# A change to a kernel

A Trainium2 kernel in raw Bass. Each change is traced through the code before it is run; then its result is given, and at the end why.

## The inputs

From the reference program:

~~~python
kernel_name = 'mk_dlrm_tower_d1_rec_r8_5c25bf'
~~~

The reference program's inputs, by name, type and shape:

~~~text
dense_ctx: float32 [1024, 16]
ids: int32 [1024, 39]
tbl_0: float32 [12500, 16]
tbl_1: float32 [1250, 16]
tbl_2: float32 [1000, 16]
tbl_3: float32 [12500, 16]
tbl_4: float32 [12500, 16]
tbl_5: float32 [12500, 16]
tbl_6: float32 [125000, 16]
tbl_7: float32 [125000, 16]
tbl_8: float32 [125000, 16]
tbl_9: float32 [125000, 16]
tbl_10: float32 [1250, 16]
tbl_11: float32 [125000, 16]
tbl_12: float32 [1000, 16]
tbl_13: float32 [1000, 16]
tbl_14: float32 [125000, 16]
tbl_15: float32 [1000, 16]
tbl_16: float32 [1250, 16]
tbl_17: float32 [125000, 16]
tbl_18: float32 [12500, 16]
tbl_19: float32 [12500, 16]
tbl_20: float32 [1000, 16]
tbl_21: float32 [1000, 16]
tbl_22: float32 [125000, 16]
tbl_23: float32 [1250, 16]
tbl_24: float32 [1000, 16]
tbl_25: float32 [1250, 16]
tbl_26: float32 [1250, 16]
tbl_27: float32 [125000, 16]
tbl_28: float32 [12500, 16]
tbl_29: float32 [1250, 16]
tbl_30: float32 [125000, 16]
tbl_31: float32 [1000, 16]
tbl_32: float32 [12500, 16]
tbl_33: float32 [1000, 16]
tbl_34: float32 [1000, 16]
tbl_35: float32 [12500, 16]
tbl_36: float32 [125000, 16]
tbl_37: float32 [1250, 16]
tbl_38: float32 [1250, 16]
W_top1: float32 [400, 512]
b_top1: float32 [512]
W_top2: float32 [512, 256]
b_top2: float32 [256]
W_top3: float32 [256, 1]
L0_rec_f0: float32 [1521, 128]
L0_rec_f1: float32 [4992, 128]
L0_rec_f2: float32 [4992, 128]
~~~

## The kernel

This version passes the check below. Parts that the changes do not touch are left out, as marked.

~~~python
from contextlib import ExitStack
import numpy as np
import concourse.bass as bass
from concourse import mybir
F32 = mybir.dt.float32
F32R = mybir.dt.float32r
U32 = mybir.dt.uint32
ALU = mybir.AluOpType
ACT = mybir.ActivationFunctionType
AX_X = mybir.AxisListType.X
P = 128
B, F, D, G = 1024, 39, 16, 128
H1, H2 = 512, 256
DENSE = 16
ROWS3 = 96
TB = P // D
TILES = 4
GCOLS = TILES * P
BATCH = P
GROUPS = BATCH * D // GCOLS
STEPS = GROUPS * TILES
NBATCH = B // BATCH
NGROUP = GROUPS * NBATCH
SHIFTS = F // 2 + 1
SPT = P // F
KT = -(-SHIFTS // SPT)
KR = SPT * F
FX = F + 1
CYCLIC = KR + KT - 1
FB = 4
BANKS = -(-F // FB)
TOP_LOADS = 16 * 8
DENSE_BANKS = (4, 5)
W1_PIECES = tuple(range(0, F * G, 512))
W1_BANKS = (0, 1, 2, 3)
RING = 5
ACT_BANKS = (0, 3, 5, 7)
NA = len(ACT_BANKS)
DVE_BANKS = tuple(q for q in range(BANKS) if q not in ACT_BANKS)
MACS = sum(min(FB, F - FB * q) for q in DVE_BANKS)
CHAINS = 2
TERMS = NA * FB
W1_CHUNKS = 3
S3_BANK, X1_BANK, FIRST_BANK = 5, 6, 7
R3_AT = 320
SPLIT = (1, 2, 3)
NS = len(SPLIT)
FIRST_AT = (0, 0)
FIRST_MOVES = (1, 2, 3, 5)
SCALARS, STORE_SCALARS = (0, 1), (0, 4)
S3_AT = 5
X2_HIGH, X2_LOW = 0, 1
SPLIT_SCALARS = (0, 5)
PRODUCTS = ((0, 2), (0, 4), (1, 2), (1, 7), (2, 3), (2, 5), (2, 7))
HIGHS = ((0, 6), (1, 4), (1, 8))
LOWS = ((0, 7), (1, 5), (1, 9))
CIN1 = ((0, 6), (1, 1), (1, 8), (2, 6), (2, 9), (3, 2), (3, 4))
STORE_X1, SPLIT_X1 = (3, 4), (3, 5)
CIN3 = (7, 8, 9)
L1_BANKS = ((6, 0, 1, 2), (3, 4, 0, 1))
L2_BANKS = ((6, 2), (3, 4))
L3_BANKS = (7, 2)
SAMPLES = P // GROUPS
FOUR = P // SAMPLES
FETCHES = -(-F // FOUR)
AHEAD = 3
TREE = (8, 4, 2)
def layout_constants():
    mask = (np.arange(P)[:, None] // D == np.arange(TB)[None, :]).astype(np.float32)
    return mask, np.eye(P, dtype=np.float32)
def grouped_ids(ids, sizes):
    padded = np.zeros((B, FETCHES * FOUR), ids.dtype)
    padded[:, :F] = ids
    base = np.zeros(FETCHES * FOUR, np.uint32)
    base[1:F] = np.cumsum(sizes)[:F - 1]
    grouped = padded.reshape(NBATCH, GROUPS, SAMPLES, FETCHES, FOUR).transpose(0, 4, 2, 1, 3)
    base = np.broadcast_to(base.reshape(FETCHES, FOUR).T[:, None, None, :], (FOUR, SAMPLES, GROUPS, FETCHES))
    return grouped.reshape(NBATCH, P, GROUPS * FETCHES), base.reshape(P, GROUPS * FETCHES)
def pair_rows():
    k, i, f = np.ogrid[:KT, :SPT, :F]
    g, h = (f - KT * i) % F, (f + k) % F
    apart = KT * i + k + 0 * f
    return g * F + h, h * F + g, apart
def cin_tower(nc, dense_ctx, ids, first_row, tables, w_top1, b_top1, w_top2, b_top2, w_top3,
              w0_pair, w0_mirror, f1, f2, c_mask, c_eye, rows, out):
    with ExitStack() as ctx:
        def sb(name, shape, dt=F32):
            return ctx.enter_context(nc.sbuf_tensor(name, shape, dt))
        def sem(name):
            return ctx.enter_context(nc.semaphore(name))
        w1_high = sb("w1_high", [P, F * G], F32R)
        w1_low = sb("w1_low", [P, F * G], F32R)
        w2 = sb("w2", [P, F, G])
        w0 = sb("w0", [KR, KT, G])
        w0_high = sb("w0_high", [KR, NS, G], F32R)
        w0_low = sb("w0_low", [KR, NS, G], F32R)
        mask = sb("mask", [P, TB])
        eye = sb("eye", [P, P])
        ids_now = sb("ids_now", [P, GROUPS * FETCHES], U32)
        x0_in = sb("x0_in", [P, 2, FETCHES, D])
        ids_base = sb("ids_base", [P, GROUPS * FETCHES], U32)
        row_at = sb("row_at", [P, GROUPS * FETCHES], U32)
        x0_cols = sb("x0_cols", [CYCLIC, BATCH * D])
        x0_first = sb("x0_first", [KR, 2, GCOLS])
        prods = sb("prods", [P, KT, GCOLS])
        prods_high = sb("prods_high", [KR, NS, GCOLS], F32R)
        prods_low = sb("prods_low", [KR, NS, GCOLS], F32R)
        x1_high = sb("x1_high", [P, 2, GCOLS], F32R)
        x1_low = sb("x1_low", [P, 2, GCOLS], F32R)
        x0_scal = sb("x0_scal", [P, 2, TILES, F])
        x0_hl = sb("x0_hl", [P, 2, TILES, F], F32R)
        x0_diag = sb("x0_diag", [P, 2, 2, TILES, TB, FX], F32R)
        terms = sb("terms", [P, 2, TERMS, G])
        x2 = sb("x2", [P, 2, G])
        x2_high = sb("x2_high", [P, G], F32R)
        x2_low = sb("x2_low", [P, G], F32R)
        s3 = sb("s3", [P, FX, BATCH])
        r1 = sb("r1", [P, B])
        r2 = sb("r2", [P, B])
        r3 = sb("r3", [P, B])
        wt1 = sb("wt1", [P, 3, H1])
        wt1_dense = sb("wt1_dense", [ROWS3, H1])
        wt1_stack = sb("wt1_stack", [ROWS3, H1], F32R)
        wt2 = sb("wt2", [P, H1 // P, H2])
        wt3 = sb("wt3", [P, H2 // P])
        bt1 = sb("bt1", [P, H1 // P])
        bt2 = sb("bt2", [P, H2 // P])
        dense_rows = sb("dense_rows", [P, NBATCH, ROWS3])
        dense_t = sb("dense_t", [ROWS3, B], F32R)
        w1_raw = s3[:, :, :].rearrange("p f b -> p (f b)")[:, 0:F * G]
        terms_flat = terms[:, :, :, :].rearrange("p a t g -> p (a t g)")
        w0_a, w0_b = (terms_flat[0:KR, i * KT * G:(i + 1) * KT * G] for i in range(2))
        h1 = terms_flat[:, 0:2 * H1 // P * 512].rearrange("p (h c n) -> p h c n", h=2, c=H1 // P)
        h2 = prods[:, 0:2 * H2 // P, :].rearrange("p (h c) n -> p h c n", h=2)
        y_row = x0_cols[0:1, 0:B]
        ps = ctx.enter_context(nc.psum_tensor("ps", [P, 8, 512], F32))
        s_ids = sem("ids_loaded")
        s_const = sem("constants_loaded")
        s_w1 = [sem(f"w1_loaded{c}") for c in range(W1_CHUNKS)]
        s_w0 = sem("w0_loaded")
        s_w2 = sem("w2_loaded")
        s_top = sem("mlp_weights_loaded")
# ... lines 143 to 149 left out
        s_w0s = sem("w0_folded")
        s_w0h = sem("w0_high_ready")
        s_w0l = sem("w0_low_ready")
        s_row = sem("rows_numbered")
        s_load = sem("x0_cols_loaded")
        s_put = sem("rows_put_by_table")
        s_first = [sem(f"first_factor_moved{i}") for i in range(2)]
        s_second = [sem(f"second_factor_moved{k}") for k in range(1, KT)]
        s_prod = sem("products_ready")
        s_high = sem("product_highs_ready")
        s_low = sem("product_lows_ready")
        s_cin1 = sem("x1_chunks_summed")
        s_x1h = sem("x1_high_ready")
        s_x1l = sem("x1_low_ready")
        s_r1 = sem("r1_ready")
        s_st = sem("scalars_turned")
        s_scal = sem("scalars_stored")
        s_sch = sem("scalar_highs_ready")
        s_scl = sem("scalar_lows_ready")
# ... lines 169 to 195 left out
        def banks_before(kind, n):
            t, q = divmod(n, BANKS)
            return t * len(kind) + sum(1 for k in kind if k < q)
        def macs_before(n):
            t, q = divmod(n, BANKS)
            return t * MACS + sum(min(FB, F - FB * k) for k in DVE_BANKS if k < q)
        def put(queue, bt, j):
            queue.wait_ge(s_gather[j % 2], (bt * (GROUPS // 2) + j // 2 + 1) * (16 * FETCHES))
            queue.dma_start(rows[j % GROUPS].rearrange("(n p) d -> p n d", p=P), x0_in[:, j % 2, :, :]).then_inc(s_put, 16)
        def load_cols(queue, gf, j):
            g = j % GROUPS
            queue.wait_ge(s_put, gf * 16 + 16)
            source = rows[g].rearrange("(f b) d -> f (b d)", b=SAMPLES)
            for i in range(SPT + 1):
                n = min(F, CYCLIC - i * F)
                queue.dma_start(x0_cols[i * F:i * F + n, g * GCOLS:(g + 1) * GCOLS], source[0:n, :]).then_inc(s_load, 16)
        def move_first(queue, j):
            at = j % GROUPS * GCOLS
            for i in range(SPT):
                row = -KT * i % F
                queue.dma_start(x0_first[i * F:(i + 1) * F, j % 2, :], x0_cols[row:row + F, at:at + GCOLS]) \
                    .then_inc(s_first[j % 2], 16)
        def move_second(queue, k, j):
            at = j % GROUPS * GCOLS
            queue.dma_start(prods[0:KR, k, :], x0_cols[k:k + KR, at:at + GCOLS]).then_inc(s_second[k - 1], 16)
        def prologue_then_batches(eng, step, prologue, tail):
            prologue()
            for u in range(2):
                step(0, u, False)
            for bt in range(NBATCH - 1):
                for u in range(2, STEPS + 2):
                    step(bt, u, False)
            for u in range(2, STEPS):
                step(NBATCH - 1, u, True)
            tail(NBATCH - 1)
        block = ctx.enter_context(nc.Block())
        @block.sync
        def _(sp):
# ... lines 234 to 244 left out
            def load_ids(bt):
                sp.wait_ge(s_row, bt)
                sp.dma_start(ids_now[:, :], ids[bt].bitcast(U32)).then_inc(s_ids, 16)
            def load_late():
                sp.dma_start(w2[:, :, :], f2.rearrange("(f g) m -> g f m", g=G)).then_inc(s_w2, 16)
                sp.dma_start(wt1[:, :, :], w_top1[0:3 * P, :].rearrange("(k p) n -> p k n", p=P)).then_inc(s_top, 16)
                for i in range(3):
                    sp.dma_start(wt1_dense[32 * i:32 * i + DENSE, :], w_top1[3 * P:3 * P + DENSE, :]).then_inc(s_top, 16)
                sp.dma_start(wt2[:, :, :], w_top2.rearrange("(k p) n -> p k n", p=P)).then_inc(s_top, 16)
                sp.dma_start(wt3[:, :], w_top3[:, :]).then_inc(s_top, 16)
                sp.dma_start(bt1[:, :], b_top1[:, :]).then_inc(s_top, 16)
                sp.dma_start(bt2[:, :], b_top2[:, :]).then_inc(s_top, 16)
            def put_diag(j):
                for b in range(TB):
                    at = slice(b * D, (b + 1) * D)
                    sp.dma_start(x0_diag[at, j % 2, :, :, b, 0:F].bitcast(F32), x0_hl[at, :, :, :].bitcast(F32)) \
                        .then_inc(s_diag[j % 2], 16)
            def move_diag(gf, j):
                sp.wait_ge(s_scl, gf + 1)
                sp.wait_ge(s_s3, gf * TILES - TILES + CREDIT_S3)
                put_diag(j)
            def move_seconds(gf, j):
                for k in range(1, KT):
                    sp.wait_ge(s_cin1, gf * KT - KT + k + 1)
                    move_second(sp, k, j)
            def next_cols(gf, j):
                sp.wait_ge(s_load, gf * (16 * (SPT + 1)) + 16 * (SPT + 1))
                move_first(sp, j)
            def feed(bt, j, more=True):
                gf = bt * GROUPS + j
                if more:
                    put(sp, bt, j + 1)
                    load_cols(sp, gf + 1, j + 1)
                    next_cols(gf + 1, j + 1)
                move_diag(gf, j)
                if more:
                    move_seconds(gf + 1, j + 1)
            load_ids(1)
            put(sp, 0, 0)
            load_cols(sp, 0, 0)
            sp.wait_ge(s_load, 16 * (SPT + 1))
            for k in FIRST_MOVES:
                move_second(sp, k, 0)
            next_cols(1, 1)
            move_seconds(1, 1)
            sp.wait_ge(s_ones, 2)
            sp.wait_ge(s_scl, 1)
            put_diag(0)
            load_late()
            for j in range(1, GROUPS + 1):
                feed(0, j)
            for bt in range(1, NBATCH - 1):
                load_ids(bt + 1)
                for j in range(1, GROUPS + 1):
                    feed(bt, j)
            for j in range(1, GROUPS):
                feed(NBATCH - 1, j, j < GROUPS - 1)
            for h in range(2):
                sp.wait_ge(s_oute, h + 1)
# ... lines 304 to 307 left out
        def _(pool):
            pool.sem_inc(s_x2, CREDIT_X2)
            def number_rows():
                pool.tensor_tensor(row_at[:, :], ids_now[:, :], ids_base[:, :], ALU.add).then_inc(s_row, 1)
            def gather(j, n):
                at = j % GROUPS * FETCHES + n
                pool.indirect_dma_start(
                    out=x0_in[:, j % 2, n, :], out_offset=None, in_=tables,
                    in_offset=bass.IndirectOffsetOnAxis(ap=row_at[:, at:at + 1], axis=0),
                ).then_inc(s_gather[j % 2], 16)
            def prologue():
                pool.wait_ge(s_ids, 32)
                number_rows()
                pool.wait_ge(s_row, 1)
                for j in range(AHEAD):
                    if j >= 2:
                        pool.wait_ge(s_put, 16 * (j - 1))
                    for n in range(FETCHES):
                        gather(j, n)
            def add_up(bt, u):
                t = terms[:, u % 2]
                pool.wait_ge(s_ya, bt * (STEPS * NA) + NA * (u + 1) + CREDIT_A)
                pool.wait_ge(s_mac, bt * (STEPS * MACS) + MACS * (u + 1) + CREDIT_MAC)
                for i, n in enumerate(TREE):
                    if i:
                        pool.wait_ge(s_tree, bt * (STEPS * len(TREE)) + len(TREE) * u + i)
                    nc.gpsimd.tensor_tensor(t[:, 0:n], t[:, 0:n], t[:, n:2 * n], ALU.add).then_inc(s_tree, 1)
                pool.wait_ge(s_tree, bt * (STEPS * len(TREE)) + len(TREE) * (u + 1))
                if bt * STEPS + u > 1:
                    pool.wait_ge(s_x2l, bt * STEPS + u - 1)
                nc.gpsimd.tensor_tensor(x2[:, u % 2], t[:, 0], t[:, 1], ALU.add).then_inc(s_x2, 1)
            def gathers(u):
                t = u % TILES
                return range(FETCHES * t // TILES, FETCHES * (t + 1) // TILES)
# ... lines 342 to 354 left out
            for u in range(STEPS):
                if u == 0:
                    pool.wait_ge(s_put, (NBATCH * GROUPS - 2) * 16)
                add_up(NBATCH - 1, u)
                if u < TILES:
                    for n in gathers(u):
                        gather(u // TILES + AHEAD, n)
        @block.tensor
        def _(pe):
            pe.sem_inc(s_s3, CREDIT_S3)
            def turn_scalars(gf, j, first=False):
                pe.wait_ge(s_const, 16 * 2)
                pe.wait_ge(s_scal, gf)
                if not first:
                    pe.wait_ge(s_r1, gf)
                for t in range(TILES):
                    at = (j % GROUPS * TILES + t) * P
                    mm = nc.tensor.transpose(ps[:, X1_BANK, t * F:(t + 1) * F],
                                             x0_cols[0:F, at:at + P], eye[0:F, 0:F])
                mm.then_inc(s_st, 1)
            def cin1(gf, k, first=False):
                if k == 0:
                    pe.wait_ge(s_scal, gf + 1)
                if k in SPLIT and not first:
                    i = SPLIT.index(k)
                    pe.wait_ge(s_low, gf * NS - NS + i + 1)
                    passes = ((w0_high[:, i, :], prods_high[:, i, :]), (w0_low[:, i, :], prods_high[:, i, :]),
                              (w0_high[:, i, :], prods_low[:, i, :]))
                else:
                    pe.wait_ge(s_prod, gf * KT + k + 1)
                    passes = ((w0[:, k, :], prods[0:KR, k, :]),)
                for n, (w, x) in enumerate(passes):
                    mm = nc.tensor.matmul(ps[:, X1_BANK, :], w, x, start=(k == 0 and n == 0),
                                          stop=(k == KT - 1 and n == len(passes) - 1))
                mm.then_inc(s_cin1, 1)
            def cin2(bt, u, q, scalars_next):
                n = BANKS * u + q
                old = n - RING
                if old % BANKS in ACT_BANKS:
                    pe.wait_ge(s_ya, bt * (STEPS * NA) + banks_before(ACT_BANKS, old + 1) + CREDIT_A)
                else:
                    pe.wait_ge(s_mac, bt * (STEPS * MACS) + macs_before(old + 1) + CREDIT_MAC)
                if u % TILES == 0 and q == 0:
                    pe.wait_ge(s_x1h, bt * GROUPS + u // TILES + 1)
                    pe.wait_ge(s_x1l, bt * GROUPS + u // TILES + 1)
                par, at = u // TILES % 2, u % TILES * P
                width = min(FB, F - FB * q) * G
                y = ps[:, n % RING, 0:width]
                high = w1_high[:, q * FB * G:q * FB * G + width]
                low = w1_low[:, q * FB * G:q * FB * G + width]
                nc.tensor.matmul(y, x1_high[:, par, at:at + P], high, start=True, stop=False)
                nc.tensor.matmul(y, x1_high[:, par, at:at + P], low, start=False, stop=False)
                if scalars_next:
                    pe.wait_ge(s_load, (bt * GROUPS + u // TILES + 2) * (16 * (SPT + 1)))
                nc.tensor.matmul(y, x1_low[:, par, at:at + P], high, start=False, stop=True) \
                    .then_inc(s_y, 1)
            def sum_s3(bt, u):
# ... lines 412 to 422 left out
                nc.tensor.matmul(s3_sum, x2_high[:, :], low, start=False, stop=False)
                nc.tensor.matmul(s3_sum, x2_low[:, :], high, start=False, stop=True).then_inc(s_s3, 1)
            def cin3(bt, lo, hi):
                if lo == 0:
                    pe.wait_ge(s_s3e, bt * STEPS + STEPS + CREDIT_S3E)
                for f in range(lo, hi):
                    mm = nc.tensor.matmul(ps[:, S3_BANK, R3_AT:R3_AT + BATCH], w2[:, f, :], s3[:, f, :],
                                          start=(f == 0), stop=(f == F - 1))
                if hi == F:
                    mm.then_inc(s_l3, 1)
            def prologue():
                pe.wait_ge(s_const, 16 * 2)
                pe.wait_ge(s_dense, 16 * 3)
                for c, bank in enumerate(DENSE_BANKS):
                    for i in range(4):
                        mm = nc.tensor.transpose(ps[0:ROWS3, bank, i * P:(i + 1) * P],
                                                 dense_rows[:, 4 * c + i, :], eye[:, :])
                    mm.then_inc(s_den, 1)
                pe.wait_ge(s_load, 16 * (SPT + 1))
                turn_scalars(0, 0, True)
                pe.wait_ge(s_w0s, 1)
                pe.wait_ge(s_dene, len(DENSE_BANKS))
                pe.wait_ge(s_denl, len(DENSE_BANKS))
                for k in range(KT):
                    cin1(0, k, True)
                pe.wait_ge(s_w0h, NS)
                pe.wait_ge(s_w0l, NS)
                pe.wait_ge(s_w1h, len(W1_PIECES))
                pe.wait_ge(s_w1l, len(W1_PIECES))
            def step(bt, u, last):
                tile, j = u % TILES, u // TILES + 1
                front = not (last and j == GROUPS)
                gf = bt * GROUPS + j
                for q in range(BANKS):
                    scalars = front and (tile, q) == SCALARS
                    cin2(bt, u, q, scalars)
                    if q == S3_AT and u >= 2:
                        sum_s3(bt, u)
                    if scalars:
                        turn_scalars(gf, j)
                    if front and (tile, q) in CIN1:
                        n = CIN1.index((tile, q))
                        cin1(gf, n)
                    if u == 1 and q == BANKS - 1:
                        pe.wait_ge(s_w2, 16)
                    if u == STEPS + 1 and q in CIN3:
                        part = CIN3.index(q)
                        cin3(bt, F * part // len(CIN3), F * (part + 1) // len(CIN3))
            def layer1(h):
                cols = slice(h * 512, (h + 1) * 512)
                terms1 = [(wt1[:, k, :], x) for k, x in enumerate((r1, r2, r3))] + [(wt1_stack, dense_t)]
                for c, bank in enumerate(L1_BANKS[h]):
                    if h == 0 and bank < RING:
                        pe.wait_ge(s_ya, NBATCH * STEPS * NA + CREDIT_A)
                        pe.wait_ge(s_mac, NBATCH * STEPS * MACS + CREDIT_MAC)
                    for k, (w, x) in enumerate(terms1):
                        if w is wt1_stack:
                            pe.wait_ge(s_wdl, 1)
                        mm = nc.tensor.matmul(ps[:, bank, :], w[:, c * P:(c + 1) * P], x[:, cols],
                                              start=(k == 0), stop=(k == len(terms1) - 1))
                    mm.then_inc(s_h1, 1)
            def layer2(h):
                for c, bank in enumerate(L2_BANKS[h]):
                    for k in range(H1 // P):
                        if c == 0:
                            pe.wait_ge(s_h1e, 4 * h + k + 1)
                        mm = nc.tensor.matmul(ps[:, bank, :], wt2[:, k, c * P:(c + 1) * P],
                                              h1[:, h, k, :], start=(k == 0), stop=(k == H1 // P - 1))
                    mm.then_inc(s_h2, 1)
            def layer3(h):
                for k in range(H2 // P):
                    pe.wait_ge(s_h2e, 2 * h + k + 1)
                    mm = nc.tensor.matmul(ps[0:1, L3_BANKS[h], :], wt3[:, k:k + 1], h2[:, h, k, :],
                                          start=(k == 0), stop=(k == H2 // P - 1))
                mm.then_inc(s_out, 1)
            def tail(bt):
                sum_s3(bt, STEPS)
# ... lines 500 to 505 left out
                layer3(0)
                pe.wait_ge(s_r, 2 * NBATCH + CREDIT_R)
                layer1(1)
                layer2(1)
# ... lines 510 to 512 left out
        def _(act):
# ... lines 514 to 522 left out
            def store_scalars(gf, j, guard):
                act.wait_ge(s_st, gf + 1)
                if guard:
                    act.wait_ge(s_mac, gf * (TILES * MACS) - TILES * MACS + CREDIT_MAC)
                    if j > 1:
                        act.wait_ge(s_s3, gf * TILES - 2 * TILES + 1 + CREDIT_S3)
                turned = ps[:, X1_BANK, 0:TILES * F].rearrange("p (t f) -> p t f", f=F)
                if guard:
                    before = gf - 1
                    act.wait_ge(s_diag[before % 2], (before // 2 + 1) * (16 * TB))
                nc.scalar.activation(x0_hl[:, 0, :, :], turned, ACT.Copy).then_inc(s_sch, 1)
                nc.scalar.activation(x0_scal[:, j % 2, :, :], turned, ACT.Copy).then_inc(s_scal, 1)
            def store_first(bt, j):
                act.wait_ge(s_first[j % 2], (bt * (GROUPS // 2) + j // 2 + 1) * (16 * SPT))
                if j > 0:
                    act.wait_ge(s_prod, (bt * GROUPS + j) * KT)
                nc.scalar.activation(ps[0:KR, FIRST_BANK, :], x0_first[:, j % 2, :], ACT.Copy).then_inc(s_fps, 1)
            def split_high(gf, i):
                act.wait_ge(s_prod, gf * KT + SPLIT[i] + 1)
                nc.scalar.activation(prods_high[:, i, :], prods[0:KR, SPLIT[i], :], ACT.Copy).then_inc(s_high, 1)
            def store_x1(gf, j):
                act.wait_ge(s_cin1, gf * KT + KT)
                nc.scalar.activation(x1_high[:, j % 2, :], ps[:, X1_BANK, :], ACT.Copy).then_inc(s_x1h, 1)
            def scale(bt, u, q):
                if q == ACT_BANKS[0]:
                    act.wait_ge(s_x2, bt * STEPS + u - 1 + CREDIT_X2)
                    if u % TILES == 0:
                        act.wait_ge(s_scal, bt * GROUPS + u // TILES + 1)
                act.wait_ge(s_y, bt * (STEPS * BANKS) + BANKS * u + q + 1)
                for i in range(FB):
                    f = FB * q + i
                    op = nc.scalar.activation(
                        terms[:, u % 2, FB * ACT_BANKS.index(q) + i, :],
                        ps[:, (BANKS * u + q) % RING, i * G:(i + 1) * G], ACT.Copy,
                        scale=x0_scal[:, u // TILES % 2, u % TILES, f:f + 1])
                op.then_inc(s_ya, 1)
            def split_x2_high(bt, u):
                act.wait_ge(s_x2, bt * STEPS + u - 1 + CREDIT_X2)
                act.wait_ge(s_s3, bt * STEPS + u - 2 + CREDIT_S3)
                nc.scalar.activation(x2_high[:, :], x2[:, u % 2, :], ACT.Copy).then_inc(s_x2h, 1)
            def store_s3(bt, u):
                if u == 2:
                    act.wait_ge(s_r, bt * 2 + CREDIT_R)
                act.wait_ge(s_s3, bt * STEPS + u - 1 + CREDIT_S3)
                at = (u - 2) * TB
                nc.scalar.activation(s3[:, :, at:at + TB],
                                     ps[:, S3_BANK, 0:TB * FX].rearrange("p (b f) -> p f b", f=FX),
                                     ACT.Copy).then_inc(s_s3e, 1)
            def store_r(bt):
                act.wait_ge(s_s3e, bt * STEPS + STEPS + CREDIT_S3E)
                nc.scalar.activation(r2[:, bt * BATCH:(bt + 1) * BATCH], s3[:, F, :], ACT.Copy).then_inc(s_r, 1)
                act.wait_ge(s_l3, bt + 1)
                nc.scalar.activation(r3[:, bt * BATCH:(bt + 1) * BATCH], ps[:, S3_BANK, R3_AT:R3_AT + BATCH],
                                     ACT.Copy).then_inc(s_r, 1)
            def prologue():
                for c, bank in enumerate(DENSE_BANKS):
                    act.wait_ge(s_den, c + 1)
                    nc.scalar.activation(dense_t[:, c * 512:(c + 1) * 512], ps[0:ROWS3, bank, :],
                                         ACT.Copy).then_inc(s_dene, 1)
                act.wait_ge(s_w0s, 1)
                for i, k in enumerate(SPLIT):
                    nc.scalar.activation(w0_high[:, i, :], w0[:, k, :], ACT.Copy).then_inc(s_w0h, 1)
                for i, at in enumerate(W1_PIECES):
                    n = min(512, F * G - at)
                    act.wait_ge(s_w1[(at + n - 1) * W1_CHUNKS // (F * G)], 16)
                    if i >= len(W1_BANKS):
                        act.wait_ge(s_w1l, i - len(W1_BANKS) + 1)
                    nc.scalar.activation(ps[:, W1_BANKS[i % len(W1_BANKS)], 0:n], w1_raw[:, at:at + n],
                                         ACT.Copy).then_inc(s_w1p, 1)
                    nc.scalar.activation(w1_high[:, at:at + n], w1_raw[:, at:at + n], ACT.Copy).then_inc(s_w1h, 1)
                act.wait_ge(s_load, 16 * (SPT + 1))
                move_first(act, 0)
                for k in range(1, KT):
                    if k not in FIRST_MOVES:
                        move_second(act, k, 0)
                store_scalars(0, 0, False)
                store_first(0, 0)
                act.wait_ge(s_put, 16)
                put(act, 0, 1)
                load_cols(act, 1, 1)
                store_x1(0, 0)
            def step(bt, u, last):
                tile, j = u % TILES, u // TILES + 1
                front = not (last and j == GROUPS)
                gf = bt * GROUPS + j
                for q in range(BANKS):
                    if q in ACT_BANKS:
                        scale(bt, u, q)
                    if q == X2_HIGH and u >= 2:
                        split_x2_high(bt, u)
                    if front and (tile, q) == FIRST_AT:
                        store_first(bt, j)
                    if q == S3_AT + 1 and u >= 2:
                        store_s3(bt, u)
                    if front and (tile, q) == STORE_SCALARS:
                        store_scalars(gf, j, True)
                    if front and (tile, q) in HIGHS:
                        split_high(gf, HIGHS.index((tile, q)))
                    if front and (tile, q) == STORE_X1:
                        store_x1(gf, j)
                if u == STEPS + 1:
                    store_r(bt)
            def store_h1(h, banks=range(H1 // P)):
                for c in banks:
                    bank = L1_BANKS[h][c]
                    act.wait_ge(s_h1, 4 * h + c + 1)
                    nc.scalar.activation(h1[:, h, c, :], ps[:, bank, :], ACT.Relu,
                                         bias=bt1[:, c:c + 1]).then_inc(s_h1e, 1)
            def store_h2(h):
                for c, bank in enumerate(L2_BANKS[h]):
                    act.wait_ge(s_h2, 2 * h + c + 1)
                    nc.scalar.activation(h2[:, h, c, :], ps[:, bank, :], ACT.Relu,
                                         bias=bt2[:, c:c + 1]).then_inc(s_h2e, 1)
            def store_y(h):
                act.wait_ge(s_out, h + 1)
                nc.scalar.activation(y_row[:, h * 512:(h + 1) * 512], ps[0:1, L3_BANKS[h], :],
                                     ACT.Copy).then_inc(s_oute, 1)
            def split_dense_weights():
                act.wait_ge(s_top, TOP_LOADS)
                nc.scalar.activation(wt1_stack[:, :], wt1_dense[:, :], ACT.Copy).then_inc(s_wdh, 1)
            def tail(bt):
                split_x2_high(bt, STEPS)
# ... lines 645 to 656 left out
            prologue_then_batches(act, step, prologue, tail)
        @block.vector
        def _(dve):
            dve.sem_inc(s_mac, CREDIT_MAC)
            def multiply(bt, j, k):
                if k == 0:
                    dve.wait_ge(s_fps, bt * GROUPS + j + 1)
                else:
                    dve.wait_ge(s_second[k - 1], (bt * GROUPS + j + 1) * 16)
                at = j % GROUPS * GCOLS
                second = prods[0:KR, k, :] if k else x0_cols[0:KR, at:at + GCOLS]
                nc.vector.tensor_tensor(prods[0:KR, k, :], second, ps[0:KR, FIRST_BANK, :], ALU.mult) \
                    .then_inc(s_prod, 1)
            def split_low(gf, i):
                dve.wait_ge(s_high, gf * NS - NS + i + 1)
                nc.vector.tensor_tensor(prods_low[:, i, :], prods[0:KR, SPLIT[i], :],
                                        prods_high[:, i, :].bitcast(F32), ALU.subtract).then_inc(s_low, 1)
            def split_x1(gf, j):
                dve.wait_ge(s_x1h, gf + 1)
                nc.vector.tensor_tensor(x1_low[:, j % 2, :], ps[:, X1_BANK, :],
                                        x1_high[:, j % 2, :].bitcast(F32), ALU.subtract).then_inc(s_x1l, 1)
                nc.vector.tensor_reduce(r1[:, gf * (GCOLS // D):(gf + 1) * (GCOLS // D)],
                                        ps[:, X1_BANK, :].rearrange("p (b d) -> p b d", d=D),
                                        AX_X, ALU.add).then_inc(s_r1, 1)
            def split_scalars(gf, j):
                dve.wait_ge(s_sch, gf + 1)
                dve.wait_ge(s_scal, gf + 1)
                nc.vector.tensor_tensor(x0_hl[:, 1, :, :], x0_scal[:, j % 2, :, :], x0_hl[:, 0, :, :].bitcast(F32),
                                        ALU.subtract).then_inc(s_scl, 1)
            def split_x2_low(bt, u):
                dve.wait_ge(s_x2, bt * STEPS + u - 1 + CREDIT_X2)
                dve.wait_ge(s_x2h, bt * STEPS + u - 1)
                nc.vector.tensor_tensor(x2_low[:, :], x2[:, u % 2, :], x2_high[:, :].bitcast(F32),
                                        ALU.subtract).then_inc(s_x2l, 1)
            def mac(bt, u, q):
                if q == DVE_BANKS[0]:
                    dve.wait_ge(s_ya, bt * (STEPS * NA) + NA * u + 1 + CREDIT_A)
                    if u % TILES == 0:
                        dve.wait_ge(s_scal, bt * GROUPS + u // TILES + 1)
                dve.wait_ge(s_y, bt * (STEPS * BANKS) + BANKS * u + q + 1)
                done = macs_before(q)
                for i in range(min(FB, F - FB * q)):
# ... lines 699 to 702 left out
                    if n >= CHAINS:
                        dve.wait_ge(s_mac, bt * (STEPS * MACS) + MACS * u + n - CHAINS + 1 + CREDIT_MAC)
                    nc.vector.scalar_tensor_tensor(out=acc, in0=y, scalar=x0, in1=acc, op0=ALU.mult,
                                                   op1=ALU.add).then_inc(s_mac, 1)
            def prologue():
                nc.vector.memset(dense_rows[:, :, :], 0.0).then_inc(s_pad, 1)
                nc.vector.memset(wt1_dense[:, :], 0.0).then_inc(s_pad, 1)
                nc.vector.memset(x0_diag[:, :, :, :, :, :].bitcast(F32), 0.0).then_inc(s_zero, 1)
                dve.wait_ge(s_zero, 1)
                dve.wait_ge(s_const, 16 * 2)
                for i in range(2):
                    nc.vector.tensor_copy(x0_diag[:, i, 0, :, :, F], mask[:, :].unsqueeze(1).to_broadcast([P, TILES, TB])) \
                        .then_inc(s_ones, 1)
                for c, bank in enumerate(DENSE_BANKS):
                    low = dense_t[32:64, c * 512:(c + 1) * 512]
                    dve.wait_ge(s_dene, c + 1)
                    nc.vector.tensor_tensor(low, ps[32:64, bank, :], low.bitcast(F32), ALU.subtract).then_inc(s_denl, 1)
                dve.wait_ge(s_w0, 32)
                nc.vector.tensor_tensor(w0[:, :, :].rearrange("r k m -> r (k m)"), w0_a, w0_b, ALU.add) \
                    .then_inc(s_w0s, 1)
                dve.wait_ge(s_w0h, NS)
                for i, k in enumerate(SPLIT):
                    nc.vector.tensor_tensor(w0_low[:, i, :], w0[:, k, :], w0_high[:, i, :].bitcast(F32),
                                            ALU.subtract).then_inc(s_w0l, 1)
                for i, at in enumerate(W1_PIECES):
                    n = min(512, F * G - at)
                    dve.wait_ge(s_w1p, i + 1)
                    dve.wait_ge(s_w1h, i + 1)
                    nc.vector.tensor_tensor(w1_low[:, at:at + n], ps[:, W1_BANKS[i % len(W1_BANKS)], 0:n],
                                            w1_high[:, at:at + n].bitcast(F32), ALU.subtract).then_inc(s_w1l, 1)
                for k in range(KT):
                    multiply(0, 0, k)
                split_x1(0, 0)
                split_scalars(0, 0)
            def step(bt, u, last):
                tile, j = u % TILES, u // TILES + 1
                front = not (last and j == GROUPS)
                gf = bt * GROUPS + j
                for q in range(BANKS):
                    if q in DVE_BANKS:
                        mac(bt, u, q)
                    if q == X2_LOW and u >= 2:
                        split_x2_low(bt, u)
                    if front and (tile, q) == SPLIT_SCALARS:
                        split_scalars(gf, j)
                    if front and (tile, q) in PRODUCTS:
                        multiply(bt, j, PRODUCTS.index((tile, q)))
                    if front and (tile, q) in LOWS:
                        split_low(gf, LOWS.index((tile, q)))
                    if front and (tile, q) == SPLIT_X1:
                        split_x1(gf, j)
            def tail(bt):
                split_x2_low(bt, STEPS)
                low = wt1_stack[64:96, :]
                dve.wait_ge(s_wdh, 1)
                nc.vector.tensor_tensor(low, wt1_dense[64:96, :], low.bitcast(F32), ALU.subtract).then_inc(s_wdl, 1)
                split_x2_low(bt, STEPS + 1)
            prologue_then_batches(dve, step, prologue, tail)
TOP = ("W_top1", "b_top1", "W_top2", "b_top2", "W_top3")
def kernel(**inputs):
# ... lines 763 to 784 left out
    for name, x in named.items():
        a = np.ascontiguousarray(x)
        arrays["in_" + name] = a
        ap[name] = nc.dram_tensor("in_" + name, a.shape, mybir.dt.from_np(a.dtype), kind="ExternalInput").ap()
    out = nc.dram_tensor("out_y", (B, 1), F32, kind="ExternalOutput").ap()
    rows = nc.dram_tensor("x0_rows", (GROUPS, FETCHES * P, D), F32, kind="Internal").ap()
# ... lines 791 to 796 left out
~~~

## The check

Each version is built for the chip and then run in the instruction-level simulator with its race detector on. The run must end, and the outputs must be finite and agree with the reference within bounds. A version can fail by a data race, a semaphore race, a deadlock, NaN or inf, wrong values, a read of memory that it has not written, or a refusal by the build. The simulator fills memory that was never written with NaN and refuses most reads of bytes that still belong to an earlier tile.

## Change 1, to the kernel above

~~~diff
--- before.py
+++ after.py
@@ -43,18 +43,24 @@
 W1_CHUNKS = 3
 S3_BANK, X1_BANK, FIRST_BANK = 5, 6, 7
 R3_AT = 320
-SPLIT = (1, 2, 3)
+SHIFT_OF = (0, KT - 1) + tuple(range(1, KT - 1))
+REST, SPLIT = 1, (2, 3, 4)
 NS = len(SPLIT)
+KH = (SPT - 1) * F
 FIRST_AT = (0, 0)
 FIRST_MOVES = (1, 2, 3, 5)
 SCALARS, STORE_SCALARS = (0, 1), (0, 4)
 S3_AT = 5
 X2_HIGH, X2_LOW = 0, 1
 SPLIT_SCALARS = (0, 5)
-PRODUCTS = ((0, 2), (0, 4), (1, 2), (1, 7), (2, 3), (2, 5), (2, 7))
-HIGHS = ((0, 6), (1, 4), (1, 8))
-LOWS = ((0, 7), (1, 5), (1, 9))
-CIN1 = ((0, 6), (1, 1), (1, 8), (2, 6), (2, 9), (3, 2), (3, 4))
+PRODUCTS = ((0, 2), (0, 4), (1, 2), (1, 7), (2, 1), (2, 5), (2, 7))
+HIGHS = ((0, 6), (1, 4), (1, 8), (2, 2))
+LOWS = ((0, 7), (1, 5), (1, 9), (2, 3))
+MOVE_LOWS = (0, 8)
+CIN1 = ((0, 6), (1, 3), (1, 8), (2, 1), (2, 6), (2, 9), (3, 2), (3, 4))
+CIN1_OF = (0, REST, 2, REST, 3, 4, 5, 6)
+SLOTS = len(CIN1)
+REST_SLOTS = tuple(n for n, k in enumerate(CIN1_OF) if k == REST)
 STORE_X1, SPLIT_X1 = (3, 4), (3, 5)
 CIN3 = (7, 8, 9)
 L1_BANKS = ((6, 0, 1, 2), (3, 4, 0, 1))
@@ -78,6 +84,7 @@
     return grouped.reshape(NBATCH, P, GROUPS * FETCHES), base.reshape(P, GROUPS * FETCHES)
 def pair_rows():
     k, i, f = np.ogrid[:KT, :SPT, :F]
+    k = np.array(SHIFT_OF)[k]
     g, h = (f - KT * i) % F, (f + k) % F
     apart = KT * i + k + 0 * f
     return g * F + h, h * F + g, apart
@@ -105,6 +112,8 @@
         prods = sb("prods", [P, KT, GCOLS])
         prods_high = sb("prods_high", [KR, NS, GCOLS], F32R)
         prods_low = sb("prods_low", [KR, NS, GCOLS], F32R)
+        rest = sb("rest", [KR, GCOLS], F32R)
+        w0_rest = sb("w0_rest", [KR, 2, G], F32R)
         x1_high = sb("x1_high", [P, 2, GCOLS], F32R)
         x1_low = sb("x1_low", [P, 2, GCOLS], F32R)
         x0_scal = sb("x0_scal", [P, 2, TILES, F])
@@ -125,11 +134,11 @@
         wt3 = sb("wt3", [P, H2 // P])
         bt1 = sb("bt1", [P, H1 // P])
         bt2 = sb("bt2", [P, H2 // P])
-        dense_rows = sb("dense_rows", [P, NBATCH, ROWS3])
         dense_t = sb("dense_t", [ROWS3, B], F32R)
         w1_raw = s3[:, :, :].rearrange("p f b -> p (f b)")[:, 0:F * G]
         terms_flat = terms[:, :, :, :].rearrange("p a t g -> p (a t g)")
         w0_a, w0_b = (terms_flat[0:KR, i * KT * G:(i + 1) * KT * G] for i in range(2))
+        dense_rows = r2[:, 0:NBATCH * ROWS3].rearrange("p (c k) -> p c k", k=ROWS3)
         h1 = terms_flat[:, 0:2 * H1 // P * 512].rearrange("p (h c n) -> p h c n", h=2, c=H1 // P)
         h2 = prods[:, 0:2 * H2 // P, :].rearrange("p (h c) n -> p h c n", h=2)
         y_row = x0_cols[0:1, 0:B]
@@ -156,6 +165,8 @@
         s_first = [sem(f"first_factor_moved{i}") for i in range(2)]
         s_second = [sem(f"second_factor_moved{k}") for k in range(1, KT)]
         s_prod = sem("products_ready")
+        s_rest = sem("rest_lows_moved")
+        s_wrest = sem("w0_rest_moved")
         s_high = sem("product_highs_ready")
         s_low = sem("product_lows_ready")
         s_cin1 = sem("x1_chunks_summed")
@@ -217,7 +228,11 @@
                     .then_inc(s_first[j % 2], 16)
         def move_second(queue, k, j):
             at = j % GROUPS * GCOLS
-            queue.dma_start(prods[0:KR, k, :], x0_cols[k:k + KR, at:at + GCOLS]).then_inc(s_second[k - 1], 16)
+            row, n = SHIFT_OF[k], KH if k == REST else KR
+            queue.dma_start(prods[0:n, k, :], x0_cols[row:row + n, at:at + GCOLS]).then_inc(s_second[k - 1], 16)
+        def move_rest(queue, i):
+            queue.dma_start(rest[KH:KR, :].bitcast(F32), prods_low[i * F:(i + 1) * F, 0, :].bitcast(F32)) \
+                .then_inc(s_rest, 16)
         def prologue_then_batches(eng, step, prologue, tail):
             prologue()
             for u in range(2):
@@ -264,9 +279,12 @@
                 sp.wait_ge(s_s3, gf * TILES - TILES + CREDIT_S3)
                 put_diag(j)
             def move_seconds(gf, j):
-                for k in range(1, KT):
-                    sp.wait_ge(s_cin1, gf * KT - KT + k + 1)
-                    move_second(sp, k, j)
+                for n in range(1, SLOTS):
+                    sp.wait_ge(s_cin1, gf * SLOTS - SLOTS + n + 1)
+                    if n == REST_SLOTS[0] and gf > 1:
+                        move_rest(sp, 1)
+                    if n != REST_SLOTS[0 if gf == 1 else 1]:
+                        move_second(sp, CIN1_OF[n], j)
             def next_cols(gf, j):
                 sp.wait_ge(s_load, gf * (16 * (SPT + 1)) + 16 * (SPT + 1))
                 move_first(sp, j)
@@ -279,6 +297,9 @@
                 move_diag(gf, j)
                 if more:
                     move_seconds(gf + 1, j + 1)
+                else:
+                    sp.wait_ge(s_cin1, gf * SLOTS + REST_SLOTS[0] + 1)
+                    move_rest(sp, 1)
             load_ids(1)
             put(sp, 0, 0)
             load_cols(sp, 0, 0)
@@ -286,6 +307,10 @@
             for k in FIRST_MOVES:
                 move_second(sp, k, 0)
             next_cols(1, 1)
+            sp.wait_ge(s_w0l, 1)
+            for i in range(2):
+                sp.dma_start(w0_rest[KH:KR, i, :].bitcast(F32), w0_rest[i * F:(i + 1) * F, 0, :].bitcast(F32)) \
+                    .then_inc(s_wrest, 16)
             move_seconds(1, 1)
             sp.wait_ge(s_ones, 2)
             sp.wait_ge(s_scl, 1)
@@ -372,20 +397,31 @@
                     mm = nc.tensor.transpose(ps[:, X1_BANK, t * F:(t + 1) * F],
                                              x0_cols[0:F, at:at + P], eye[0:F, 0:F])
                 mm.then_inc(s_st, 1)
-            def cin1(gf, k, first=False):
+            def cin1(gf, n, first=False):
+                k, half = CIN1_OF[n], REST_SLOTS.index(n) if n in REST_SLOTS else 0
+                cols = slice(0, GCOLS)
                 if k == 0:
                     pe.wait_ge(s_scal, gf + 1)
-                if k in SPLIT and not first:
+                if k == REST and first:
+                    pe.wait_ge(s_prod, k + 1)
+                    cols = slice(half * 256, half * 256 + 256)
+                    passes = ((w0[0:KH, k, :], prods[0:KH, k, cols]),)
+                elif k == REST:
+                    pe.wait_ge(s_wrest, 32)
+                    pe.wait_ge(s_rest, (gf - 1) * 32 + half * 16 + 16)
+                    passes = ((w0_rest[:, half, :], rest[:, :]),)
+                elif k in SPLIT and not first:
                     i = SPLIT.index(k)
-                    pe.wait_ge(s_low, gf * NS - NS + i + 1)
+                    pe.wait_ge(s_low, (gf - 1) * (NS + 1) + i + 2)
+                    low = prods_low[:, (i + 1) % NS, :]
                     passes = ((w0_high[:, i, :], prods_high[:, i, :]), (w0_low[:, i, :], prods_high[:, i, :]),
-                              (w0_high[:, i, :], prods_low[:, i, :]))
+                              (w0_high[:, i, :], low))
                 else:
                     pe.wait_ge(s_prod, gf * KT + k + 1)
                     passes = ((w0[:, k, :], prods[0:KR, k, :]),)
-                for n, (w, x) in enumerate(passes):
-                    mm = nc.tensor.matmul(ps[:, X1_BANK, :], w, x, start=(k == 0 and n == 0),
-                                          stop=(k == KT - 1 and n == len(passes) - 1))
+                for i, (w, x) in enumerate(passes):
+                    mm = nc.tensor.matmul(ps[:, X1_BANK, cols], w, x, start=(k == 0 and i == 0),
+                                          stop=(n == SLOTS - 1 and i == len(passes) - 1))
                 mm.then_inc(s_cin1, 1)
             def cin2(bt, u, q, scalars_next):
                 n = BANKS * u + q
@@ -443,10 +479,10 @@
                 pe.wait_ge(s_w0s, 1)
                 pe.wait_ge(s_dene, len(DENSE_BANKS))
                 pe.wait_ge(s_denl, len(DENSE_BANKS))
-                for k in range(KT):
-                    cin1(0, k, True)
-                pe.wait_ge(s_w0h, NS)
-                pe.wait_ge(s_w0l, NS)
+                for n in range(SLOTS):
+                    cin1(0, n, True)
+                pe.wait_ge(s_w0h, NS + 1)
+                pe.wait_ge(s_w0l, NS + 1)
                 pe.wait_ge(s_w1h, len(W1_PIECES))
                 pe.wait_ge(s_w1l, len(W1_PIECES))
             def step(bt, u, last):
@@ -538,10 +574,15 @@
                     act.wait_ge(s_prod, (bt * GROUPS + j) * KT)
                 nc.scalar.activation(ps[0:KR, FIRST_BANK, :], x0_first[:, j % 2, :], ACT.Copy).then_inc(s_fps, 1)
             def split_high(gf, i):
-                act.wait_ge(s_prod, gf * KT + SPLIT[i] + 1)
-                nc.scalar.activation(prods_high[:, i, :], prods[0:KR, SPLIT[i], :], ACT.Copy).then_inc(s_high, 1)
+                k = ((REST,) + SPLIT)[i]
+                act.wait_ge(s_prod, gf * KT + k + 1)
+                if k == REST:
+                    act.wait_ge(s_cin1, (gf - 1) * SLOTS + REST_SLOTS[1] + 1)
+                    nc.scalar.activation(rest[0:KH, :], prods[0:KH, k, :], ACT.Copy).then_inc(s_high, 1)
+                else:
+                    nc.scalar.activation(prods_high[:, i - 1, :], prods[0:KR, k, :], ACT.Copy).then_inc(s_high, 1)
             def store_x1(gf, j):
-                act.wait_ge(s_cin1, gf * KT + KT)
+                act.wait_ge(s_cin1, gf * SLOTS + SLOTS)
                 nc.scalar.activation(x1_high[:, j % 2, :], ps[:, X1_BANK, :], ACT.Copy).then_inc(s_x1h, 1)
             def scale(bt, u, q):
                 if q == ACT_BANKS[0]:
@@ -580,6 +621,7 @@
                     nc.scalar.activation(dense_t[:, c * 512:(c + 1) * 512], ps[0:ROWS3, bank, :],
                                          ACT.Copy).then_inc(s_dene, 1)
                 act.wait_ge(s_w0s, 1)
+                nc.scalar.activation(w0_rest[0:KH, 0, :], w0[0:KH, REST, :], ACT.Copy).then_inc(s_w0h, 1)
                 for i, k in enumerate(SPLIT):
                     nc.scalar.activation(w0_high[:, i, :], w0[:, k, :], ACT.Copy).then_inc(s_w0h, 1)
                 for i, at in enumerate(W1_PIECES):
@@ -618,6 +660,9 @@
                         store_scalars(gf, j, True)
                     if front and (tile, q) in HIGHS:
                         split_high(gf, HIGHS.index((tile, q)))
+                    if front and (tile, q) == MOVE_LOWS:
+                        act.wait_ge(s_low, (gf - 1) * (NS + 1) + 1)
+                        move_rest(act, 0)
                     if front and (tile, q) == STORE_X1:
                         store_x1(gf, j)
                 if u == STEPS + 1:
@@ -663,14 +708,23 @@
                     dve.wait_ge(s_fps, bt * GROUPS + j + 1)
                 else:
                     dve.wait_ge(s_second[k - 1], (bt * GROUPS + j + 1) * 16)
-                at = j % GROUPS * GCOLS
-                second = prods[0:KR, k, :] if k else x0_cols[0:KR, at:at + GCOLS]
-                nc.vector.tensor_tensor(prods[0:KR, k, :], second, ps[0:KR, FIRST_BANK, :], ALU.mult) \
+                at, n = j % GROUPS * GCOLS, KH if k == REST else KR
+                second = prods[0:n, k, :] if k else x0_cols[0:KR, at:at + GCOLS]
+                nc.vector.tensor_tensor(prods[0:n, k, :], second, ps[0:n, FIRST_BANK, :], ALU.mult) \
                     .then_inc(s_prod, 1)
             def split_low(gf, i):
-                dve.wait_ge(s_high, gf * NS - NS + i + 1)
-                nc.vector.tensor_tensor(prods_low[:, i, :], prods[0:KR, SPLIT[i], :],
-                                        prods_high[:, i, :].bitcast(F32), ALU.subtract).then_inc(s_low, 1)
+                dve.wait_ge(s_high, (gf - 1) * (NS + 1) + i + 1)
+                k = ((REST,) + SPLIT)[i]
+                if k == REST:
+                    if gf > 1:
+                        dve.wait_ge(s_cin1, (gf - 2) * SLOTS + SLOTS + CIN1_OF.index(SPLIT[-1]) + 1)
+                    nc.vector.tensor_tensor(prods_low[0:KH, 0, :], prods[0:KH, k, :],
+                                            rest[0:KH, :].bitcast(F32), ALU.subtract).then_inc(s_low, 1)
+                else:
+                    if i == NS:
+                        dve.wait_ge(s_rest, gf * 32)
+                    nc.vector.tensor_tensor(prods_low[:, i % NS, :], prods[0:KR, k, :],
+                                            prods_high[:, i - 1, :].bitcast(F32), ALU.subtract).then_inc(s_low, 1)
             def split_x1(gf, j):
                 dve.wait_ge(s_x1h, gf + 1)
                 nc.vector.tensor_tensor(x1_low[:, j % 2, :], ps[:, X1_BANK, :],
@@ -720,7 +774,9 @@
                 dve.wait_ge(s_w0, 32)
                 nc.vector.tensor_tensor(w0[:, :, :].rearrange("r k m -> r (k m)"), w0_a, w0_b, ALU.add) \
                     .then_inc(s_w0s, 1)
-                dve.wait_ge(s_w0h, NS)
+                dve.wait_ge(s_w0h, NS + 1)
+                nc.vector.tensor_tensor(w0_rest[0:KH, 1, :], w0[0:KH, REST, :], w0_rest[0:KH, 0, :].bitcast(F32),
+                                        ALU.subtract).then_inc(s_w0l, 1)
                 for i, k in enumerate(SPLIT):
                     nc.vector.tensor_tensor(w0_low[:, i, :], w0[:, k, :], w0_high[:, i, :].bitcast(F32),
                                             ALU.subtract).then_inc(s_w0l, 1)
~~~

### Trace

1. The diff in order, as facts.
- Constants: shift order SHIFT_OF, REST = 1, SPLIT = (2,3,4), KH; PRODUCTS, HIGHS, LOWS, CIN1 slots; MOVE_LOWS, CIN1_OF, SLOTS.
- `pair_rows`: remaps k through SHIFT_OF.
- Buffers: `rest` and `w0_rest` are added; `dense_rows` becomes a view of `r2`.
- Semaphores: `s_rest` and `s_wrest` are added.
- SP: `move_second` (row, count), `move_rest`, `move_seconds`, the `else` of `feed`, and a prologue copy into `w0_rest`.
- PE: `cin1` by slot, with column halves in X1_BANK for group 0; prologue counts NS + 1.
- ACT: `split_high`, `store_x1` count, `w0_rest` high, MOVE_LOWS.
- DVE: `multiply` row count, `split_low` slots, `w0_rest` low.

2. Shapes. F = 39, SPT = 3, SHIFTS = 20, KT = 7, KR = 117, CYCLIC = 123, KH = 78, SHIFT_OF = (0,6,1,2,3,4,5), SLOTS = 8, REST_SLOTS = (1,3). The largest reads of `x0_cols` are rows 6..83 for REST and 5..121 for k = 6, both inside 123. For shift 6, `apart` is 6, 13, 20. The block i = 2 is distance 20, which on a cycle of 39 is distance 19 again and was already surplus to 20 shifts. So its 39 rows can be dropped, provided the left-out host lines give it weight zero; they are not printed, but SHIFTS = 20 needs it. `np.array(SHIFT_OF)[k]` keeps shape (7,1,1).

3. Does the REST arithmetic give three products? `rest[0:78]` holds x high. Slot 1 uses `w0_rest[:,0]`: rows 0..77 are w high, and rows 78..116 are copied from rows 0..38 of w high, meeting `prods_low[0:39,0]`. Slot 3 uses `w0_rest[:,1]`: rows 0..77 are w low, and rows 78..116 come from rows 39..77 of w high, meeting `prods_low[39:78,0]`. Together: high·high, high·low over all 78 rows, low·high. Right.

4. Who writes `w0_rest` first? ACT writes [0:78,0] and increments `s_w0h`; DVE waits 4 and writes [0:78,1], which makes `s_w0l` 1; SP waits 1 and issues two DMAs to rows 78..116. PE waits `s_wrest` 32, the full total of both, which the Trainium skill requires before data counts as landed.

5. Group 0. Slots 1 and 3 multiply `w0[0:78,1]` with columns 0..255 and 256..511. Slot 0 has start over all 512 columns, so every `has_written` bit of the bank is set and later matmuls add. The REST halves each add once. `s_cin1` reaches 8, and `store_x1(0,0)` waits 8. Stop falls at slot 7.

6. `move_seconds(1,1)`: n = 1 skipped; n = 2 waits 3 and moves k = 2; n = 3 waits 4 and moves REST, after both halves were read; n = 7 waits 8. For gf = 2, n = 1 waits 10, issues `move_rest(sp,1)` for group 1, then refills `prods[0:78,1]`; n = 3 is skipped. Could ACT or DVE still be reading that product? Count 10 means slot 1 of group 1 ran, after `s_rest` 16, after ACT saw `s_low` 1, after DVE read it, after ACT's high. Ordered.

7. Rows 78..116 of `rest`. Move 0 (ACT) of gf follows `split_high(gf,0)`, which waited `(gf-1)*8+4`: slot 3 of the previous group is done. Move 1 follows slot 1 of gf. So the two queues alternate on `s_rest`: at gf = 16, move 0 takes it 480 to 496, PE slot 1 waits 496, move 1 takes it to 512, slot 3 waits 512. No wait can be met by a mix of two DMAs.

8. `prods_low` slots. REST uses 0, k = 2 uses 1, k = 3 uses 2, k = 4 uses 3 % 3 = 0; PE reads `(i + 1) % 3` = 1, 2, 0. Is slot 0 overwritten early? The k = 4 write waits `s_rest` gf*32, both moves having landed. The next REST write waits `(gf-1)*8+6`, and CIN1_OF.index(4) = 5, so that is exactly the k = 4 matmul. Slots 1 and 2, and `prods_high`, are guarded through the new product, whose second factor was moved only after slot 2, 4 or 5.
Counts: `s_high` and `s_low` rise by 4 per group from gf = 1; PE waits `(gf-1)*4+i+2`, giving 2, 3, 4 at gf = 1 and 122, 123, 124 at gf = 31.

9. Can the new waits close a cycle? In block gf: ACT (0,6) high, DVE (0,7) low, ACT (0,8) move 0, PE (1,3) slot 1. SP must pass put, load, first factor of gf+1 and `move_diag(gf)` before move 1. Group j+1 was gathered a block earlier. `move_diag` needs `s_scl` gf+1 from DVE (0,5) and `s_s3` 4gf−4 over the credit, reached by the sum at PE (1,5). Then SP sees `s_cin1` gf*8+2 and issues move 1. PE waits for it at (2,1), DVE at (2,3); everything SP needs lies earlier in both streams. DVE (2,1) makes product 4, ACT (2,2) its high, DVE (2,3) its low, PE uses it at (2,9). No cycle.

10. Ends. In batch 7, `feed(7,3,False)` has gf = 31, waits 31*8+2 = 250 and issues the last move 1. `feed(6,4)` covers group 29's second factors, and steps u = 16, 17 carry gf = bt*4+5 consistently.

11. `dense_rows` in `r2`: 8*96 = 768 of 1024 columns. PE transposes it in the prologue, ACT waits `s_den` 2 there, and ACT's first write of `r2` is in `store_r(0)`. Ordered. Its loading DMA lines are left out but keep the same name and shape. Space: 3072 bytes leave, 2048 + 1024 arrive, so growth is zero.

12. Unwritten data and legality. Rows 78..116 of `prods[:,1]` are no longer products; `cin1`, highs and lows all stop at 78 for REST, and `h2` is written before read. The change's engine operands start at partition 0; only DMAs address partitions 39 and 78. SP and ACT DMAs keep F32 on both sides, so no cast is asked of HWDGE, which the Trainium skill reserves to GpSimd. The `rest` matmul has F32R on both operands. Left-out `sum_s3` and tail lines are not judged.

13. Weighing: no printed fault. The riskiest new access is the reuse of `prods_low` slot 0 for k = 4 while DMAs read REST lows from it; `dve.wait_ge(s_rest, gf * 32)` closes it, and step 9 shows this wait can be met. A pass is forecast.

Verdict before the run: it passes the check (chance of passing: 88 in 100).

### Result

The version passed the check.

## Why change 1 passed

A near version failed with a data race:

~~~text
RaceCondition: Single-core race (core 0)
WRITE(prods) without proper synchronization with prior op READ(prods) which is PE instruction #16, but this WRITE is only synchronized with PE instructions through #14. The current op is SDMA packets on HWDGE queue of SP (qSPDynamicHW) engines 0,1,2,3,4,5,6,7,8,9,10,11,12 (#22 on engine 0).
Prior Instruction I-3522 :  PE Matmult wait:S[products_ready]>=2 out=[dt.float32@ps_set+3328:[[4096, 128], [1, 256]]] in=[dt.float32@prods_set+768:[[3584, 78], [1, 256]], dt.float32@w0_set+128:[[896, 78], [1, 128]]] start_tensor_calc=False stop_tensor_calc=False tile_size=(128, 128) tile_position=(0, 0)  update:S[x1_chunks_summed]++1
[cut]
~~~

From that version to this one:

~~~diff
--- before.py
+++ after.py
@@ -284,5 +284,5 @@
                     if n == REST_SLOTS[0] and gf > 1:
                         move_rest(sp, 1)
-                    if n != REST_SLOTS[1]:
+                    if n != REST_SLOTS[0 if gf == 1 else 1]:
                         move_second(sp, CIN1_OF[n], j)
             def next_cols(gf, j):
@@ -298,4 +298,7 @@
                 if more:
                     move_seconds(gf + 1, j + 1)
+                else:
+                    sp.wait_ge(s_cin1, gf * SLOTS + REST_SLOTS[0] + 1)
+                    move_rest(sp, 1)
             load_ids(1)
             put(sp, 0, 0)
~~~

The easiest place to break is the refill of `prods[0:78, 1, :]` for group 1. Group 0 multiplies REST straight from `prods` in two column halves, slots 1 and 3 of `CIN1_OF`. Later groups multiply `rest` instead, so PE no longer reads that product. `if n != REST_SLOTS[0 if gf == 1 else 1]` skips n = 1 at gf = 1 and refills at n = 3, behind `s_cin1` 4, when both halves are done. For gf > 1 it refills at n = 1.

The near version tested `n != REST_SLOTS[1]`, so at gf = 1 it refilled behind `s_cin1` 2, with slot 3 still to read. The message names that read: `prods_set+768` is 512 + 256, the second half of REST over 78 partitions, waiting `products_ready>=2`. The write is ordered only through PE #14, slot 1; the read is #16, slot 3. Engines 0 to 12 fit 78 rows, which 13 divides. The deciding rule, a refill must follow the last read, is in the code and the message.

The other differing lines, the `else` with `move_rest(sp, 1)`, serve group 31. Without them `s_rest` would end at 976 while slot 3 waits for 992, so a hang is likely. This was not run, as the race was reported first.

On a chip. No chip run of this version is shown, and a pass in the simulator leaves that open.

The trace in hindsight. The forecast was right. Step 6 decided it: "n = 3 waits 4 and moves REST, after both halves were read" is the ordering that the near version lacked. Step 10 closes the other differing lines, with 31*8+2 = 250 for the last move. Step 2 rests partly on left-out host lines for the weights of the dropped block, and step 11 on a left-out loading DMA for `dense_rows`; the pass settles both for the simulator only. It also settles the slot reuse of step 8 and the absence of a cycle in step 9, again for the simulator.

To carry over. When a product is read in pieces only in the first group, check that the first refill waits for the last piece rather than the first, and that the last group still gets the move which normally rides on the next group's refills.
